# Two dense-adjacency graph layers, each with residual and layer normalisation

A Trainium2 kernel in raw Bass, and a series of changes to it. Each change is traced through the code, then its result is given.

The adjacency is processed in four quarters of 1024 output rows, first for layer 0 and then for layer 1, and each quarter runs through 32 blocks. The sync engine loads blocks into `raw` and `raw2`, the scalar engine rounds each into `ahi`, the vector engine puts the remainder in `alo`, and the tensor engine accumulates three products per block in each `ps` bank it uses. The work that follows a quarter (dense layers, merge, residual, statistics and normalisation in layer 0; projection, residual, statistics, normalisation and store in layer 1) is placed at fixed block steps of the next quarter; the last quarter of layer 1 has none, and its work comes at the end. Pool raises variances and degrees to the power -0.5. Orders between engines, and the orders within one engine that issue alone does not give, are set by counted semaphores.

## The inputs

The reference program's inputs, by name, type and shape:

~~~text
x: float32 [4096, 128]
adj: float32 [4096, 4096]
L0_gnn_x2: float32 [4096, 128]
L0_gnn_eps1: float32 [1]
L0_gnn_eps2: float32 [1]
L0_gnn_W1: float32 [3, 128, 128]
L0_gnn_b1: float32 [3, 128]
L0_gnn_W2: float32 [3, 128, 128]
L0_gnn_b2: float32 [3, 128]
L0_gnn_Wm: float32 [128, 256]
L0_gnn_bm: float32 [128]
L1_gnn_W: float32 [128, 128]
L1_gnn_b: float32 [128]
~~~

## The kernel

This version passes the check below.

~~~python
from contextlib import ExitStack
import concourse.bass as bass
from concourse import mybir
F32 = mybir.dt.float32
F32R = mybir.dt.float32r
ALU = mybir.AluOpType
ACT = mybir.ActivationFunctionType
P = 128
N = 4096
QUARTERS = 4
QW = N // QUARTERS
KB = QW // P
HB = KB // 2
JB = N // P
PAIRS = JB // 2
CW = 512
CH = QW // CW
M = 2 * CH
LAYERS = 3
RAW = 4
RAW2 = 4
SPLIT = 4
LN_EPS = 1e-5
TINY = 1.1754944e-38
W1_AT = 0
W2_AT = W1_AT + LAYERS * P
WM_AT = W2_AT + LAYERS * P
WO_AT = WM_AT + 2 * P
BM_AT = WO_AT + P
BO_AT = BM_AT + P
B1_AT = BO_AT + P
B2_AT = B1_AT + LAYERS
EPS_AT = B2_AT + LAYERS
PARAMS = EPS_AT + 2
PE_DENSE = ({3: 0, 5: 1, 8: 2}, {1: 0, 3: 1, 5: 2})
PE_MERGE = (10, 7)
PE_PROJECT = 1
ACT_EVACUATE = 2
ACT_RELU = tuple({k + SPLIT: l for k, l in plan.items()} for plan in PE_DENSE)
DVE_RESIDUAL = tuple(k + SPLIT for k in PE_MERGE)
STATISTICS = (2, 4)
TB = 32
GROUPS = P // TB
DVE_AGGREGATE = tuple(k + 1 + KB // s for k, s in zip(DVE_RESIDUAL, STATISTICS))
DVE_TURN = (5, 4)
DVE_BASE = (10, 7)
DVE_SHIFT = tuple(k + 2 for k in DVE_AGGREGATE)
ACT_NORM = (22, 18)
ACT_COPY_AY = 1
DVE_MAKE_Y = (KB + 4, 2 * KB + 4, 3 * KB + 4, 22)
ACT_ROUND_Y = tuple(k + 1 for k in DVE_MAKE_Y)
DVE_SPLIT_Y = tuple(k + 2 for k in DVE_MAKE_Y)
AHEAD = 3
DVE_RESIDUAL2 = PE_PROJECT + SPLIT
DVE_STATISTICS2 = DVE_RESIDUAL2 + KB
DVE_AGGREGATE2 = DVE_STATISTICS2 + KB // 2
DVE_SHIFT2 = DVE_AGGREGATE2 + 3
ACT_NORM2 = DVE_SHIFT2 + 2
X_PIECES = [(0, 0, 2), (0, 2, 4), (0, 4, KB), (1, 0, KB), (2, 0, KB), (3, 0, KB)]
X_PIECE_AT = {KB * q + k: i for i, (q, k, _) in enumerate(X_PIECES)}
X_AFTER = {1: 1, 3: 2, 7: 3, 12: 4, 20: 5}
def build(nc, a_t, x12, params, out):
    with ExitStack() as ctx:
        def sb(name, shape, dt=F32):
            return ctx.enter_context(nc.sbuf_tensor(name, shape, dt))
        def sem(name):
            return ctx.enter_context(nc.semaphore(name))
        x1hi = sb("x1hi", [P, QUARTERS, QW], F32R)
        x1lo = sb("x1lo", [P, QUARTERS, QW], F32R)
        with ExitStack() as first_use:
            x2s = first_use.enter_context(nc.sbuf_tensor("x2s", [P, QUARTERS, 2, QW], F32R))
            hlo = first_use.enter_context(nc.sbuf_tensor("hlo", [P, M, CW], F32R))
        raw2 = sb("raw2", [P, RAW2, 2, QW])
        yt = sb("yt", [P, KB, P])
        outn = sb("outn", [P, QW])
        x2hi, x2lo = x2s[:, :, 0, :], x2s[:, :, 1, :]
        xn = sb("xn", [P, QUARTERS, QW])
        raw = sb("raw", [P, RAW, 2, QW])
        ahi = sb("ahi", [P, SPLIT, QW], F32R)
        alo = sb("alo", [P, SPLIT, QW], F32R)
        h = sb("h", [P, M, CW])
        hhi = sb("hhi", [P, M, CW], F32R)
        rowsum = sb("rowsum", [P, QW])
        rowsum_all = sb("rowsum_all", [P, QW])
        turned = sb("turned", [P, QW])
        partial = sb("partial", [P, QW // TB])
        own = sb("own", [P, QW // TB])
        degree = sb("degree", [P, KB])
        my_group = sb("my_group", [P, QW // TB])
        same_place = sb("same_place", [P, P])
        xb = sb("xb", [P, KB, P])
        z = sb("z", [P, KB, P])
        par = sb("par", [P, PARAMS])
        whi = sb("whi", [P, WM_AT], F32R)
        wlo = sb("wlo", [P, WM_AT], F32R)
        gain = sb("gain", [P, 2])
        identity = sb("identity", [P, P])
        halves = sb("halves", [P, KB])
        stats = sb("stats", [P, KB, 6])
        mv = sb("mv", [P, KB, 2])
        vareps = sb("vareps", [P, KB])
        rstd = sb("rstd", [P, KB])
        nshift = sb("nshift", [P, KB])
        degc = sb("degc", [P, KB])
        degpos = sb("degpos", [P, KB])
        degpow = sb("degpow", [P, KB])
        dall = sb("dall", [P, QUARTERS, KB])
        ps = [ctx.enter_context(nc.psum_tensor(f"ps{i}", [P, CW], F32)) for i in range(M)]
        pd = ctx.enter_context(nc.psum_tensor("pd", [P, M, CW], F32))
        merged = pd[:, 0:2, :].rearrange("p c (k d) -> p (c k) d", d=P)
        totals = pd[:, 2, 0:QW // TB]
        params_in = sem("params_in")
        x_in = [sem(f"x_in{i}") for i in range(len(X_PIECES))]
        half_in = [sem(f"half_in{c}") for c in range(CH)]
        even_in = [None] + [sem(f"even_in{p}") for p in range(1, RAW)]
        raw_in = [sem(f"raw_in{i}") for i in range(RAW)]
        raw2_in = [sem(f"raw2_in{i}") for i in range(RAW2)]
        x_hi = sem("x_hi")
        x_split = sem("x_split")
        hi_ready = sem("hi_ready")
        lo_ready = sem("lo_ready")
        hi_half = sem("hi_half")
        lo_half = sem("lo_half")
        rowsum_step = sem("rowsum_step")
        raw_used = sem("raw_used")
        block_used = sem("block_used")
        ax_done = sem("ax_done")
        h_ready = sem("h_ready")
        hhi_ready = sem("hhi_ready")
        hlo_ready = sem("hlo_ready")
        dense_done = sem("dense_done")
        merge_done = sem("merge_done")
        xb_step = sem("xb_step")
        xb_ready = sem("xb_ready")
        turned_ready = sem("turned_ready")
        partial_ready = sem("partial_ready")
        own_ready = sem("own_ready")
        degree_ready = sem("degree_ready")
        deg_ready = sem("deg_ready")
        z_ready = sem("z_ready")
        stats_step = sem("stats_step")
        stats_ready = sem("stats_ready")
        var_ready = sem("var_ready")
        rstd_ready = sem("rstd_ready")
        norm_ready = sem("norm_ready")
        xn_ready = sem("xn_ready")
        degpow_ready = sem("degpow_ready")
        d_ready = sem("d_ready")
        yt_ready = sem("yt_ready")
        yhi_ready = sem("yhi_ready")
        base_ready = sem("base_ready")
        y_ready = sem("y_ready")
        identity_added = sem("identity_added")
        ay_done = sem("ay_done")
        ay_copied = sem("ay_copied")
        project_done = sem("project_done")
        out_ready = sem("out_ready")
        out_written = sem("out_written")
        half_written = sem("half_written")
        const_step = sem("const_step")
        const_ready = sem("const_ready")
        gain_ready = sem("gain_ready")
        whi_ready = sem("whi_ready")
        wlo_ready = sem("wlo_ready")
        as_f32 = lambda ap: ap.bitcast(F32)
        def wait(eng, s, value):
            if not isinstance(value, int) or value > 0:
                eng.wait_ge(s, value)
        x_hi_parts = (x1hi, x2hi)
        x_lo_parts = (x1lo, x2lo)
        block_of = lambda t, j: t[:, j // KB, (j % KB) * P:(j % KB + 1) * P]
        def raw_tile(layer, n):
            p = n // 2
            if layer == 0:
                return raw[:, p % RAW, n % 2, :]
            p %= RAW + RAW2
            return raw[:, p, n % 2, :] if p < RAW else raw2[:, p - RAW, n % 2, :]
        def wait_raw1(eng, q, n):
            s, turn = n // 2 % (RAW + RAW2), n // 2 // (RAW + RAW2)
            per_quarter = 16 * PAIRS // (RAW + RAW2)
            if s < RAW:
                eng.wait_ge(raw_in[s], q * per_quarter + 16 * (QUARTERS * PAIRS // RAW + turn + 1))
            else:
                eng.wait_ge(raw2_in[s - RAW], q * per_quarter + 16 * (turn + 1))
        def identities(q, n):
            return q * KB + min(max(n - q * KB + 1, 0), KB)
        def bias_rows(at):
            return par[:, at:at + P].rearrange("p (o d) -> p o d", o=1).to_broadcast([P, KB, P])
        def quarter(t, q):
            if isinstance(q, int):
                return t[:, q, :].rearrange("p (k d) -> p k d", d=P)
            return t[:, bass.ds(q, 1), :].rearrange("p o (k d) -> p (o k) d", d=P)
        block = ctx.enter_context(nc.Block())
        @block.sync
        def _(sp):
            def load_x(i):
                q, k0, k1 = X_PIECES[i]
                if q == 2:
                    sp.wait_ge(x_split, 2 * 3)
                if q == 3:
                    sp.wait_ge(x_split, 2 * 4)
                place = 2 * (q % 2)
                sp.dma_start(xn[:, place:place + 2, k0 * P:k1 * P],
                             x12[q][:, :, k0 * P:k1 * P]).then_inc(x_in[i], 16)
            load_x(0)
            for c in range(CH):
                cols = slice(c * CW, (c + 1) * CW)
                sp.dma_start(raw[:, 0, 0, cols], a_t[0][:, 0, cols]).then_inc(half_in[c], 16)
            sp.dma_start(raw[:, 0, 1], a_t[0][:, 1]).then_inc(raw_in[0], 16)
            load_x(1)
            for p in range(1, RAW):
                sp.dma_start(raw[:, p, 0], a_t[p][:, 0]).then_inc(even_in[p], 16)
                sp.dma_start(raw[:, p, 1], a_t[p][:, 1]).then_inc(raw_in[p], 16)
                if p in (1, 3):
                    load_x(2 + p // 2)
            sp.dma_start(par[:, :], params).then_inc(params_in, 16)
            def load(dst, p):
                src = a_t[p] if isinstance(p, int) else a_t[bass.ds(p, 1)].rearrange("o p t i -> (o p) t i")
                return sp.dma_start(dst, src)
            def load0(g, s):
                sp.wait_ge(raw_used, g * RAW + (s + 1 - RAW))
                load(raw[:, s], g * RAW + s).then_inc(raw_in[s], 16)
            def load2(g):
                sp.wait_ge(block_used, (QUARTERS - 1) * JB + (g + 1) * KB)
                load(raw2[:, g], RAW + g).then_inc(raw2_in[g], 16)
            groups = QUARTERS * PAIRS // RAW
            for g in (1, 2):
                for s in range(RAW):
                    load0(g, s)
                load_x(3 + g)
            with sp.Fori(3, groups - 1) as g:
                for s in range(RAW):
                    load0(g, s)
            load2(0)
            for s in range(RAW):
                load0(groups - 1, s)
                if s == 1:
                    load2(1)
            for s in range(RAW):
                sp.wait_ge(raw_used, groups * RAW + s + 1 - RAW)
                load(raw[:, s], s).then_inc(raw_in[s], 16)
                if s == 0:
                    load2(2)
            load2(3)
            with sp.Fori(1, groups * RAW // (RAW + RAW2)) as g:
                for s in range(RAW + RAW2):
                    sp.wait_ge(lo_ready, g * (2 * (RAW + RAW2)) + (QUARTERS * JB + 2 * (s + 1 - RAW - RAW2)))
                    dst, landed = (raw[:, s], raw_in[s]) if s < RAW else (raw2[:, s - RAW], raw2_in[s - RAW])
                    load(dst, g * (RAW + RAW2) + s).then_inc(landed, 16)
        @block.tensor
        def _(pe):
            def products(q, layer, n, stationary, first_wait):
                at = q * JB + (layer * QUARTERS * JB + n + 1)
                banks = [(b, c) for b in range(len(stationary)) for c in range(CH)]
                hi = [ahi[:, n % SPLIT, c * CW:(c + 1) * CW] for c in range(CH)]
                lo = [alo[:, n % SPLIT, c * CW:(c + 1) * CW] for c in range(CH)]
                first = isinstance(at, int) and at == 1
                if not first:
                    wait(pe, hi_ready, at)
                    wait(pe, lo_ready, at)
                if n in (0, JB - 1):
                    order = [(b, c, k) for b, c in banks for k in range(3)]
                else:
                    order = [(b, c, k) for b in range(len(stationary)) for k in range(3) for c in range(CH)]
                for b, c, k in order:
                    whi, wlo = stationary[b]
                    w, a = ((whi, hi), (whi, lo), (wlo, hi))[k]
                    bank = b * CH + c
                    if n == 0 and k == 0:
                        first_wait(bank)
                        if first and b == 0:
                            pe.wait_ge(lo_half if c == 0 else lo_ready, 1)
                    mm = pe.matmul(ps[bank][:, :], block_of(w, n), a[c],
                                   start=(n == 0 and k == 0), stop=(n == JB - 1 and k == 2))
                    if n == JB - 1 and k == 2 and (b, c) != banks[-1]:
                        mm.then_inc(ay_done if layer else ax_done, 1)
                mm.then_inc(block_used, 1)
            def dense(q, l, plan):
                for m in range(M):
                    if plan == 0:
                        wait(pe, hlo_ready, q * (LAYERS * M) + (M * l + m + 1))
                        passes = ((whi, hhi), (whi, hlo), (wlo, hhi))
                    else:
                        wait(pe, h_ready, q * (4 * M) + (M * l + m + 1))
                        passes = ((par, h),)
                    at = (W1_AT, W2_AT)[m // CH] + l * P
                    for k, (w, a) in enumerate(passes):
                        mm = pe.matmul(pd[:, m, :], w[:, at:at + P], a[:, m, :], start=(k == 0),
                                       stop=(k == len(passes) - 1))
                    mm.then_inc(dense_done, 1)
            def merge(q):
                wait(pe, h_ready, q * (4 * M) + 4 * M)
                wait(pe, partial_ready, q + 1)
                pe.matmul(totals, same_place[:, :], partial[:, :], start=True, stop=True, skip_group_check=True)
                for k in range(KB):
                    for b in range(2):
                        mm = pe.matmul(merged[:, k, :], h[:, CH * b + k // 4, (k % 4) * P:(k % 4 + 1) * P],
                                       par[:, WM_AT + b * P:WM_AT + (b + 1) * P],
                                       start=(k % 4 == 0 and b == 0), stop=(k % 4 == 3 and b == 1),
                                       skip_group_check=True)
                mm.then_inc(merge_done, 1)
            def mlp_step(q, n, plan):
                if n in PE_DENSE[plan]:
                    if n == min(PE_DENSE[plan]):
                        wait(pe, raw_used, q * PAIRS + PAIRS)
                        wait(pe, z_ready, q)
                        wait(pe, deg_ready, 2 * q)
                    dense(q, PE_DENSE[plan][n], plan)
                if n == PE_MERGE[plan]:
                    merge(q)
            def layer0_quarter(q, before):
                def empty(bank):
                    if before is not None:
                        wait(pe, h_ready, before * (4 * M) + (bank + 1))
                for n in range(JB):
                    if before is None and n in X_PIECE_AT:
                        pe.wait_ge(x_split, 2 * (X_PIECE_AT[n] + 1))
                    products(q, 0, n, ((x1hi, x1lo), (x2hi, x2lo)), empty)
                    if before is not None:
                        mlp_step(before, n, 0)
            def project(q, chunks=CH, blocks=range(KB)):
                wait(pe, ay_copied, q * CH + chunks)
                pe.wait_ge(z_ready, q + QUARTERS)
                for k in blocks:
                    mm = pe.matmul(merged[:, k, :], h[:, k // 4, (k % 4) * P:(k % 4 + 1) * P],
                                   par[:, WO_AT:WO_AT + P], start=(k % 4 == 0), stop=(k % 4 == 3),
                                   skip_group_check=True)
                mm.then_inc(project_done, 1)
            def last_products(q):
                for c in range(CH):
                    for n in range(JB - SPLIT, JB):
                        if c == 0:
                            pe.wait_ge(hi_ready, (QUARTERS + q) * JB + n + 1)
                            pe.wait_ge(lo_ready, (QUARTERS + q) * JB + n + 1)
                        for k, (w, a) in enumerate(((x1hi, ahi), (x1hi, alo), (x1lo, ahi))):
                            mm = pe.matmul(ps[c][:, :], block_of(w, n), a[:, n % SPLIT, c * CW:(c + 1) * CW],
                                           start=False, stop=(n == JB - 1 and k == 2))
                        if c == CH - 1:
                            mm.then_inc(block_used, 1)
                            if n == JB - SPLIT + 1:
                                project(q, 1, range(KB // CH))
                    if c < CH - 1:
                        mm.then_inc(ay_done, 1)
            def layer1_quarter(q, before):
                def empty(bank):
                    if before is None:
                        wait(pe, h_ready, (QUARTERS - 1) * 4 * M + bank + 1)
                    else:
                        wait(pe, ay_copied, before * CH + (bank + 1))
                last = isinstance(q, int) and q == QUARTERS - 1
                for n in range(JB - SPLIT if last else JB):
                    if before is None and n % KB == 0:
                        pe.wait_ge(y_ready, n // KB + 1)
                    products(q, 1, n, ((x1hi, x1lo),), empty)
                    if before is None:
                        mlp_step(QUARTERS - 1, n, 1)
                    elif n == PE_PROJECT:
                        project(before)
                if last:
                    last_products(q)
            layer0_quarter(0, None)
            pe.wait_ge(const_ready, 2 + GROUPS)
            pe.wait_ge(params_in, 16)
            pe.wait_ge(wlo_ready, 1)
            with pe.Fori(1, QUARTERS) as q:
                layer0_quarter(q, q - 1)
            layer1_quarter(0, None)
            with pe.Fori(1, QUARTERS - 1) as q:
                layer1_quarter(q, q - 1)
            layer1_quarter(QUARTERS - 1, QUARTERS - 2)
            project(QUARTERS - 1, CH, range(KB // CH, KB))
        @block.scalar
        def _(act):
            def round_x(i):
                q, k0, k1 = X_PIECES[i]
                act.wait_ge(x_in[i], 16)
                for b in range(2):
                    act.activation(x_hi_parts[b][:, q, k0 * P:k1 * P], xn[:, 2 * (q % 2) + b, k0 * P:k1 * P],
                                   ACT.Copy).then_inc(x_hi, 1)
            def round_a(q, layer, n):
                p = n // 2
                if layer == 0:
                    start = isinstance(q, int) and q == 0 and p < RAW
                    if start and n == 0:
                        for c in range(CH):
                            act.wait_ge(half_in[c], 16)
                            act.activation(ahi[:, 0, c * CW:(c + 1) * CW], raw[:, 0, 0, c * CW:(c + 1) * CW],
                                           ACT.Copy).then_inc((hi_half, hi_ready)[c], 1)
                        return
                    if start and n % 2 == 0:
                        act.wait_ge(even_in[p], 16)
                    elif n % 2 == 0 or start:
                        act.wait_ge(raw_in[p % RAW], q * (16 * PAIRS // RAW) + 16 * (p // RAW + 1))
                else:
                    if n % 2 == 0:
                        wait_raw1(act, q, n)
                    if n // KB == q:
                        act.wait_ge(identity_added, identities(q, n))
                wait(act, block_used, q * JB + (layer * QUARTERS * JB + n + 1 - SPLIT))
                act.activation(ahi[:, n % SPLIT, :], raw_tile(layer, n), ACT.Copy).then_inc(hi_ready, 1)
            def round_h(q, l, m):
                wait(act, h_ready, q * (4 * M) + (M * l + m + 1))
                act.activation(hhi[:, m, :], h[:, m, :], ACT.Copy).then_inc(hhi_ready, 1)
            def evacuate(q):
                for m in range(M):
                    if m < M - 1:
                        wait(act, ax_done, q * (M - 1) + (m + 1))
                    else:
                        wait(act, block_used, q * JB + JB)
                    act.activation(h[:, m, :], ps[m][:, :], ACT.Identity,
                                   scale=gain[:, m // CH:m // CH + 1]).then_inc(h_ready, 1)
            def relu(q, l, plan):
                for m in range(M):
                    wait(act, dense_done, q * (LAYERS * M) + (M * l + m + 1))
                    at = (B1_AT, B2_AT)[m // CH] + l
                    act.activation(h[:, m, :], pd[:, m, :], ACT.Relu,
                                   bias=par[:, at:at + 1]).then_inc(h_ready, 1)
                    if plan == 0 and l < LAYERS - 1:
                        round_h(q, l + 1, m)
            def normalise(done, dst, ready, blocks):
                wait(act, norm_ready, done)
                for k in blocks:
                    i = act.activation(dst(k), z[:, k, :], ACT.Identity,
                                       scale=rstd[:, k:k + 1], bias=nshift[:, k:k + 1])
                    if k % HB == HB - 1:
                        i.then_inc(ready, 1)
            def mlp_step(q, n, plan):
                if n == ACT_EVACUATE:
                    evacuate(q)
                if plan == 0 and n in (ACT_EVACUATE + 1, ACT_EVACUATE + 2):
                    for m in range(CH):
                        round_h(q, 0, CH * (n - ACT_EVACUATE - 1) + m)
                if n in ACT_RELU[plan]:
                    relu(q, ACT_RELU[plan][n], plan)
                at, size = ACT_NORM[plan], 2
                if at <= n < at + KB // size:
                    if isinstance(q, int):
                        to = lambda k: xn[:, q, k * P:(k + 1) * P]
                    else:
                        to = lambda k: xn[:, bass.ds(q, 1), k * P:(k + 1) * P].rearrange("p o d -> p (o d)")
                    normalise(q + 1, to, xn_ready, range(size * (n - at), size * (n - at + 1)))
            def round_y(g):
                act.wait_ge(yt_ready, g + 1)
                act.wait_ge(block_used, (QUARTERS - 1) * JB + KB * (g + 1))
                act.activation(x1hi[:, g, :], yt[:, :, :].rearrange("p k d -> p (k d)"),
                               ACT.Copy).then_inc(yhi_ready, 1)
            def copy_ay(q):
                for c in range(CH):
                    if c < CH - 1:
                        wait(act, ay_done, q * (CH - 1) + (c + 1))
                    else:
                        wait(act, block_used, q * JB + (QUARTERS * JB + JB))
                    act.activation(h[:, c, :], ps[c][:, :], ACT.Copy).then_inc(ay_copied, 1)
            to_outn = lambda k: outn[:, k * P:(k + 1) * P]
            def finish(q, k):
                if k == 0:
                    wait(act, out_written, q * 16)
                normalise(q + (QUARTERS + 1), to_outn, out_ready, (k, k + 1))
            def store(q):
                wait(act, out_ready, q * 2 + 2)
                act.dma_start(out[q], outn[:, :]).then_inc(out_written, 16)
            def layer0_quarter(q, before):
                for n in range(JB):
                    round_a(q, 0, n)
                    if before is not None:
                        mlp_step(before, n, 0)
                    elif n in X_AFTER:
                        round_x(X_AFTER[n])
                    if q is QUARTERS - 1 and n in ACT_ROUND_Y[:QUARTERS - 1]:
                        round_y(ACT_ROUND_Y.index(n))
            def layer1_quarter(q, before):
                for n in range(JB):
                    round_a(q, 1, n)
                    if before is None:
                        mlp_step(QUARTERS - 1, n, 1)
                        if n == ACT_ROUND_Y[QUARTERS - 1]:
                            round_y(QUARTERS - 1)
                    else:
                        if n == ACT_COPY_AY:
                            copy_ay(before)
                        if ACT_NORM2 <= n < ACT_NORM2 + KB // 2:
                            finish(before, 2 * (n - ACT_NORM2))
                        if n == ACT_NORM2 + KB // 2:
                            store(before)
            round_x(0)
            layer0_quarter(0, None)
            act.wait_ge(params_in, 16)
            act.wait_ge(gain_ready, 1)
            act.activation(whi[:, :], par[:, 0:WM_AT], ACT.Copy).then_inc(whi_ready, 1)
            with act.Fori(1, QUARTERS - 1) as q:
                layer0_quarter(q, q - 1)
            layer0_quarter(QUARTERS - 1, QUARTERS - 2)
            layer1_quarter(0, None)
            for q in range(1, QUARTERS):
                layer1_quarter(q, q - 1)
            last = QUARTERS - 1
            copy_ay(last)
            act.wait_ge(out_written, 16 * last)
            normalise(QUARTERS + last + 1, to_outn, out_ready, range(0, HB))
            act.wait_ge(out_ready, 2 * last + 1)
            act.dma_start(out[last][:, 0:CW], outn[:, 0:CW]).then_inc(out_written, 16)
            act.wait_ge(out_ready, 2 * last + 2)
            act.dma_start(out[last][:, CW:QW], outn[:, CW:QW]).then_inc(half_written, 16)
            act.wait_ge(out_written, 16 * QUARTERS)
            act.wait_ge(half_written, 16)
        @block.vector
        def _(dve):
            def split_x(i):
                q, k0, k1 = X_PIECES[i]
                for b in range(2):
                    dve.wait_ge(x_hi, 2 * i + b + 1)
                    dve.tensor_tensor(x_lo_parts[b][:, q, k0 * P:k1 * P], xn[:, 2 * (q % 2) + b, k0 * P:k1 * P],
                                      as_f32(x_hi_parts[b][:, q, k0 * P:k1 * P]), ALU.subtract).then_inc(x_split, 1)
            def split_a(q, layer, n):
                if layer == 0 and n == 0 and isinstance(q, int) and q == 0:
                    for c in range(CH):
                        dve.wait_ge((hi_half, hi_ready)[c], 1)
                        dve.tensor_tensor(alo[:, 0, c * CW:(c + 1) * CW], raw[:, 0, 0, c * CW:(c + 1) * CW],
                                          as_f32(ahi[:, 0, c * CW:(c + 1) * CW]),
                                          ALU.subtract).then_inc((lo_half, lo_ready)[c], 1)
                    return
                wait(dve, hi_ready, q * JB + (layer * QUARTERS * JB + n + 1))
                dve.tensor_tensor(alo[:, n % SPLIT, :], raw_tile(layer, n),
                                  as_f32(ahi[:, n % SPLIT, :]), ALU.subtract).then_inc(lo_ready, 1)
            def sum_rows(q, n):
                tile = raw_tile(0, n)
                if n == 1:
                    wait(dve, raw_used, q * PAIRS)
                    dve.tensor_tensor(rowsum[:, :], raw[:, 0, 0, :], tile, ALU.add).then_inc(raw_used, 1)
                elif n % 2 == 0 and n:
                    wait(dve, raw_used, q * PAIRS + n // 2)
                    dve.tensor_tensor(rowsum[:, :], rowsum[:, :], tile, ALU.add).then_inc(rowsum_step, 1)
                elif n % 2:
                    wait(dve, rowsum_step, q * (PAIRS - 1) + n // 2)
                    to = rowsum_all if n == JB - 1 else rowsum
                    dve.tensor_tensor(to[:, :], rowsum[:, :], tile, ALU.add).then_inc(raw_used, 1)
            def split_h(q, l, m):
                wait(dve, hhi_ready, q * (LAYERS * M) + (M * l + m + 1))
                dve.tensor_tensor(hlo[:, m, :], h[:, m, :], as_f32(hhi[:, m, :]),
                                  ALU.subtract).then_inc(hlo_ready, 1)
            def residual_base(q):
                dve.tensor_tensor(xb[:, :, :], as_f32(quarter(x1hi, q)), as_f32(quarter(x1lo, q)),
                                  ALU.add).then_inc(xb_step, 1)
            def residual_bias(q):
                wait(dve, xb_step, q + 1)
                dve.tensor_tensor(xb[:, :, :], xb[:, :, :], bias_rows(BM_AT), ALU.add).then_inc(xb_ready, 1)
            def residual(q):
                wait(dve, merge_done, q + 1)
                wait(dve, xb_ready, q + 1)
                wait(dve, xn_ready, q * 2)
                dve.tensor_tensor(z[:, :, :], merged, xb[:, :, :], ALU.add).then_inc(z_ready, 1)
            def turn_rowsums(q):
                wait(dve, raw_used, q * PAIRS + PAIRS)
                dve.transpose(turned[:, :], rowsum_all[:, :]).then_inc(turned_ready, 1)
            def add_turned(q):
                wait(dve, turned_ready, q + 1)
                dve.tensor_reduce(partial[:, :], turned[:, :].rearrange("p (b r) -> p b r", r=TB),
                                  mybir.AxisListType.X, ALU.add).then_inc(partial_ready, 1)
            def degrees(q):
                dve.tensor_tensor(own[:, :], totals, my_group[:, :], ALU.mult).then_inc(own_ready, 1)
                wait(dve, own_ready, q + 1)
                dve.tensor_reduce(degree[:, :], own[:, :].rearrange("p (k g) -> p k g", g=GROUPS),
                                  mybir.AxisListType.X, ALU.add).then_inc(degree_ready, 1)
                wait(dve, degree_ready, q + 1)
                dve.tensor_scalar(degc[:, :], degree[:, :], 1.0, TINY, ALU.add, ALU.max).then_inc(deg_ready, 1)
                dve.tensor_scalar(degpos[:, :], degree[:, :], 1.0, 0.0, ALU.add, ALU.is_gt).then_inc(deg_ready, 1)
            def degree_factors(q):
                wait(dve, degpow_ready, q + 1)
                wait(dve, deg_ready, q * 2 + 2)
                to = dall[:, q, :] if isinstance(q, int) else dall[:, bass.ds(q, 1), :].rearrange("p o k -> p (o k)")
                dve.tensor_tensor(to, degpow[:, :], degpos[:, :], ALU.mult).then_inc(d_ready, 1)
            def statistics(done, blocks):
                if blocks[0] == 0:
                    wait(dve, z_ready, done)
                for i in blocks:
                    dve.bn_stats(stats[:, i, :], z[:, i, :]).then_inc(stats_step, 1)
            def statistics_taken(done):
                wait(dve, stats_step, done)
            def aggregate(blocks=range(KB), last=None):
                for k in blocks:
                    i = dve.bn_aggr(mv[:, k, :], stats[:, k, :])
                    if k == (blocks[-1] if last is None else last):
                        i.then_inc(stats_ready, 1)
            def variances(done, r=slice(0, KB)):
                wait(dve, stats_ready, done)
                dve.tensor_scalar(vareps[:, r], mv[:, r, 1], LN_EPS, None, ALU.add).then_inc(var_ready, 1)
            def shifts(done, r=slice(0, KB)):
                wait(dve, rstd_ready, done)
                dve.scalar_tensor_tensor(out=nshift[:, r], in0=mv[:, r, 0], scalar=-1.0, in1=rstd[:, r],
                                         op0=ALU.mult, op1=ALU.mult).then_inc(norm_ready, 1)
            def mlp_step(q, n, plan):
                if plan == 0:
                    if n in (ACT_EVACUATE + 1, ACT_EVACUATE + 2):
                        for m in range(CH):
                            split_h(q, 0, CH * (n - ACT_EVACUATE - 1) + m)
                    if n in ACT_RELU[0] and ACT_RELU[0][n] < LAYERS - 1:
                        for m in range(M):
                            split_h(q, ACT_RELU[0][n] + 1, m)
                if n == DVE_TURN[plan]:
                    turn_rowsums(q)
                if n == DVE_TURN[plan] + 1:
                    add_turned(q)
                if n == DVE_BASE[plan]:
                    residual_base(q)
                if n == DVE_BASE[plan] + 1:
                    residual_bias(q)
                at, size = DVE_RESIDUAL[plan] + 1, STATISTICS[plan]
                if n == at - 1:
                    residual(q)
                if n == at:
                    degrees(q)
                if at <= n < at + KB // size:
                    statistics(q + 1, range(size * (n - at), size * (n - at + 1)))
                if n == DVE_AGGREGATE[plan]:
                    aggregate()
                    variances(q + 1)
                if n == DVE_SHIFT[plan]:
                    shifts(q + 1)
                    degree_factors(q)
            def make_y(g):
                dve.wait_ge(xn_ready, 2 * (g + 1))
                dve.wait_ge(d_ready, g + 1)
                if g:
                    dve.wait_ge(yhi_ready, g)
                else:
                    dve.wait_ge(dense_done, (QUARTERS - 1) * LAYERS * M)
                d = dall[:, g, :].rearrange("p (k o) -> p k o", o=1).to_broadcast([P, KB, P])
                dve.tensor_tensor(yt[:, :, :], quarter(xn, g), d, ALU.mult).then_inc(yt_ready, 1)
            def split_y(g):
                dve.wait_ge(yhi_ready, g + 1)
                dve.tensor_tensor(quarter(x1lo, g), yt[:, :, :], as_f32(quarter(x1hi, g)),
                                  ALU.subtract).then_inc(y_ready, 1)
                dve.tensor_tensor(quarter(xn, g), quarter(xn, g), bias_rows(BO_AT), ALU.add).then_inc(base_ready, 1)
            def y_step(n, quarters):
                for g in quarters:
                    if n == DVE_MAKE_Y[g]:
                        make_y(g)
                    if n == DVE_SPLIT_Y[g]:
                        split_y(g)
            def add_identity(q, n):
                wait_raw1(dve, q, n)
                k = n % KB
                square = raw_tile(1, n)[:, k * P:(k + 1) * P]
                dve.tensor_tensor(square, square, identity[:, :], ALU.add).then_inc(identity_added, 1)
            def residual2(q, half, blocks, whole):
                if blocks[0] == half * HB:
                    dve.wait_ge(project_done, q + (1 + half))
                    dve.wait_ge(base_ready, q + 1)
                    dve.wait_ge(xn_ready, 2 * QUARTERS)
                    wait(dve, out_ready, q * 2)
                for k in blocks:
                    i = dve.scalar_tensor_tensor(out=z[:, k, :], in0=merged[:, k, :], scalar=dall[:, q, k:k + 1],
                                                 in1=xn[:, q, k * P:(k + 1) * P], op0=ALU.mult, op1=ALU.add)
                    if k == whole:
                        i.then_inc(z_ready, 1)
            def finish_step(q, n):
                if 0 <= n - DVE_RESIDUAL2 < KB:
                    k = n - DVE_RESIDUAL2
                    residual2(q, 0, (k,), KB - 1)
                if 0 <= n - DVE_STATISTICS2 < KB // 2:
                    k = 2 * (n - DVE_STATISTICS2)
                    statistics(q + (QUARTERS + 1), (k, k + 1))
                if 0 <= n - DVE_AGGREGATE2 < 2:
                    half = n - DVE_AGGREGATE2
                    aggregate(range(half * HB, (half + 1) * HB), KB - 1)
                    if half:
                        variances(q + (QUARTERS + 1))
                if n == DVE_SHIFT2:
                    shifts(q + (QUARTERS + 1))
            def layer0_quarter(q, before):
                for n in range(JB):
                    if before is not None and n == DVE_AGGREGATE[0]:
                        statistics_taken(before * KB + KB)
                    split_a(q, 0, n)
                    sum_rows(q, n)
                    if before is not None:
                        mlp_step(before, n, 0)
                    elif n in X_AFTER:
                        split_x(X_AFTER[n])
                    if q is QUARTERS - 1:
                        y_step(n, range(QUARTERS - 1))
                        if n + AHEAD >= JB:
                            add_identity(0, n + AHEAD - JB)
            def layer1_quarter(q, before):
                for n in range(JB):
                    if before is None and n == DVE_AGGREGATE[1]:
                        statistics_taken(QUARTERS * KB)
                    elif before is not None and n == DVE_AGGREGATE2:
                        statistics_taken((before + QUARTERS + 1) * KB)
                    split_a(q, 1, n)
                    if before is None:
                        mlp_step(QUARTERS - 1, n, 1)
                        y_step(n, (QUARTERS - 1,))
                    else:
                        finish_step(before, n)
                    if (n + AHEAD) // KB == q:
                        add_identity(q, n + AHEAD)
            split_x(0)
            layer0_quarter(0, None)
            dve.wait_ge(const_ready, 2 + GROUPS)
            dve.wait_ge(params_in, 16)
            dve.tensor_scalar(gain[:, :], par[:, EPS_AT:EPS_AT + 2], 1.0, 1.0, ALU.add, ALU.add).then_inc(gain_ready, 1)
            dve.wait_ge(whi_ready, 1)
            dve.tensor_tensor(wlo[:, :], par[:, 0:WM_AT], as_f32(whi[:, :]), ALU.subtract).then_inc(wlo_ready, 1)
            with dve.Fori(1, QUARTERS - 1) as q:
                layer0_quarter(q, q - 1)
            layer0_quarter(QUARTERS - 1, QUARTERS - 2)
            layer1_quarter(0, None)
            for q in range(1, QUARTERS):
                layer1_quarter(q, q - 1)
            last = QUARTERS - 1
            halves_of = [range(half * HB, (half + 1) * HB) for half in range(2)]
            for half, blocks in enumerate(halves_of):
                residual2(last, half, blocks, blocks[-1])
                if half:
                    shifts(2 * QUARTERS, slice(0, HB))
                dve.wait_ge(z_ready, QUARTERS + last + 1 + half)
                for k in blocks:
                    dve.bn_stats(stats[:, k, :], z[:, k, :]).then_inc(stats_step, 1)
                statistics_taken((QUARTERS + last) * KB + (half + 1) * HB)
                aggregate(blocks)
                variances(2 * QUARTERS + half, slice(half * HB, (half + 1) * HB))
            dve.wait_ge(rstd_ready, 2 * QUARTERS + 1)
            dve.wait_ge(out_ready, 2 * last + 1)
            for k in blocks:
                i = dve.tensor_scalar(outn[:, k * P:(k + 1) * P], z[:, k, :], mv[:, k, 0:1], rstd[:, k:k + 1],
                                      ALU.subtract, ALU.mult)
            i.then_inc(out_ready, 1)
        @block.gpsimd
        def _(pool):
            def degree_power(q):
                wait(pool, deg_ready, q * 2 + 2)
                pool.tensor_tensor(degpow[:, :], degc[:, :], halves[:, :], ALU.pow).then_inc(degpow_ready, 1)
            def norm_power(done, r=slice(0, KB)):
                wait(pool, var_ready, done)
                pool.tensor_tensor(rstd[:, r], vareps[:, r], halves[:, r], ALU.pow).then_inc(rstd_ready, 1)
            pool.memset(halves[:, :], -0.5).then_inc(const_ready, 1)
            pool.memset(identity[:, :], 0.0).then_inc(const_step, 1)
            pool.wait_ge(const_step, 1)
            pool.affine_select(out=identity[:, :], in_=identity[:, :], compare_op=ALU.not_equal, fill=1.0,
                               base=0, pattern=[[-1, P]], channel_multiplier=1).then_inc(const_ready, 1)
            pool.memset(same_place[:, :], 0.0).then_inc(const_step, 1)
            pool.memset(my_group[:, :], 0.0).then_inc(const_step, 1)
            pool.wait_ge(const_step, 3)
            place = same_place[:, :].rearrange("p (g c) -> p g c", c=TB)
            for g in range(GROUPS):
                pool.affine_select(out=place, in_=place, compare_op=ALU.not_equal, fill=1.0, base=-TB * g,
                                   pattern=[[0, GROUPS], [-1, TB]], channel_multiplier=1).then_inc(const_step, 1)
                pool.wait_ge(const_step, g + 4)
            of_group = my_group[:, :].rearrange("p (k g) -> p k g", g=GROUPS)
            for g in range(GROUPS):
                pool.memset(of_group[g * TB:(g + 1) * TB, :, g], 1.0).then_inc(const_ready, 1)
            pool.wait_ge(const_ready, 2 + GROUPS)
            with pool.Fori(0, QUARTERS) as q:
                degree_power(q)
                norm_power(q + 1)
            for q in range(QUARTERS - 1):
                norm_power(q + QUARTERS + 1)
            for half in range(2):
                norm_power(2 * QUARTERS + half, slice(half * HB, (half + 1) * HB))
_OUT = (N, P)
def kernel(**inputs):
    import numpy as np
    import concourse.bacc as bacc
    from concourse.bass_utils import run_bass_kernel_spmd
    x = {k: np.asarray(v) for k, v in inputs.items()}
    a = x["adj"].reshape(QUARTERS, P, KB, QUARTERS, P, KB // 2, 2)
    a_t = np.ascontiguousarray(a.transpose(0, 3, 5, 4, 6, 2, 1)).reshape(QUARTERS * PAIRS, P, 2, QW)
    def layers(w):
        return w.transpose(2, 0, 1).reshape(P, LAYERS * P)
    rows = lambda v: np.broadcast_to(v.reshape(1, -1), (P, v.size))
    params = np.ascontiguousarray(np.concatenate([
        layers(x["L0_gnn_W1"]), layers(x["L0_gnn_W2"]),
        x["L0_gnn_Wm"].reshape(P, 2, P).transpose(2, 1, 0).reshape(P, 2 * P),
        x["L1_gnn_W"].T, rows(x["L0_gnn_bm"]), rows(x["L1_gnn_b"]),
        x["L0_gnn_b1"].T, x["L0_gnn_b2"].T, rows(x["L0_gnn_eps1"]), rows(x["L0_gnn_eps2"]),
    ], axis=1))
    arrays = {
        "a_t": a_t,
        "x12": np.ascontiguousarray(np.stack([x["x"].reshape(QUARTERS, P, QW),
                                              x["L0_gnn_x2"].reshape(QUARTERS, P, QW)], axis=2)),
        "params": params,
    }
    nc = bacc.Bacc("TRN2", target_bir_lowering=False, num_devices=1)
    aps = [nc.dram_tensor(k, v.shape, F32, kind="ExternalInput").ap() for k, v in arrays.items()]
    out = nc.dram_tensor("out", (QUARTERS, P, QW), F32, kind="ExternalOutput").ap()
    build(nc, *aps, out)
    r = run_bass_kernel_spmd(nc, [arrays], core_ids=[0])
    return r.results[0]["out"].reshape(_OUT)
~~~

## The check

Each version is built for the chip and then run in the instruction-level simulator with its race detector on. The run must end, and the outputs must be finite and agree with the reference within bounds. A version can fail by a data race (a PSUM bank conflict among them), a semaphore race, a deadlock, NaN or inf, wrong values, a read of memory that it has not written, or a refusal by the build. The simulator fills memory that was never written with NaN and refuses most reads of bytes that still belong to an earlier tile.

## Change 1, to the kernel above

~~~diff
--- before.py
+++ after.py
@@ -53,8 +53,9 @@
 AHEAD = 3
 DVE_RESIDUAL2 = PE_PROJECT + SPLIT
 DVE_STATISTICS2 = DVE_RESIDUAL2 + KB
-DVE_AGGREGATE2 = DVE_STATISTICS2 + KB // 2
-DVE_SHIFT2 = DVE_AGGREGATE2 + 3
+ACT_SQUARES = DVE_STATISTICS2 + 1
+DVE_VARIANCE2 = ACT_SQUARES + KB // 2 + 1
+DVE_SHIFT2 = DVE_VARIANCE2 + 2
 ACT_NORM2 = DVE_SHIFT2 + 2
 X_PIECES = [(0, 0, 2), (0, 2, 4), (0, 4, KB), (1, 0, KB), (2, 0, KB), (3, 0, KB)]
 X_PIECE_AT = {KB * q + k: i for i, (q, k, _) in enumerate(X_PIECES)}
@@ -101,6 +102,10 @@
         vareps = sb("vareps", [P, KB])
         rstd = sb("rstd", [P, KB])
         nshift = sb("nshift", [P, KB])
+        zsum = sb("zsum", [P, KB])
+        nmean = sb("nmean", [P, KB])
+        squares = sb("squares", [P, KB])
+        squared = sb("squared", [P, P])
         degc = sb("degc", [P, KB])
         degpos = sb("degpos", [P, KB])
         degpow = sb("degpow", [P, KB])
@@ -140,6 +145,9 @@
         z_ready = sem("z_ready")
         stats_step = sem("stats_step")
         stats_ready = sem("stats_ready")
+        zsum_ready = sem("zsum_ready")
+        nmean_ready = sem("nmean_ready")
+        squares_ready = sem("squares_ready")
         var_ready = sem("var_ready")
         rstd_ready = sem("rstd_ready")
         norm_ready = sem("norm_ready")
@@ -451,6 +459,11 @@
                     else:
                         wait(act, block_used, q * JB + (QUARTERS * JB + JB))
                     act.activation(h[:, c, :], ps[c][:, :], ACT.Copy).then_inc(ay_copied, 1)
+            def square(q, blocks):
+                wait(act, nmean_ready, q + 1)
+                for k in blocks:
+                    act.activation(squared[:, :], z[:, k, :], ACT.Square, bias=nmean[:, k:k + 1],
+                                   accum_out=squares[:, k:k + 1]).then_inc(squares_ready, 1)
             to_outn = lambda k: outn[:, k * P:(k + 1) * P]
             def finish(q, k):
                 if k == 0:
@@ -478,6 +491,9 @@
                     else:
                         if n == ACT_COPY_AY:
                             copy_ay(before)
+                        if ACT_SQUARES <= n < ACT_SQUARES + KB // 2:
+                            k = 2 * (n - ACT_SQUARES)
+                            square(before, (k, k + 1))
                         if ACT_NORM2 <= n < ACT_NORM2 + KB // 2:
                             finish(before, 2 * (n - ACT_NORM2))
                         if n == ACT_NORM2 + KB // 2:
@@ -581,8 +597,8 @@
                     i = dve.bn_aggr(mv[:, k, :], stats[:, k, :])
                     if k == (blocks[-1] if last is None else last):
                         i.then_inc(stats_ready, 1)
-            def variances(done, r=slice(0, KB)):
-                wait(dve, stats_ready, done)
+            def variances(aggregated, r=slice(0, KB)):
+                wait(dve, stats_ready, aggregated)
                 dve.tensor_scalar(vareps[:, r], mv[:, r, 1], LN_EPS, None, ALU.add).then_inc(var_ready, 1)
             def shifts(done, r=slice(0, KB)):
                 wait(dve, rstd_ready, done)
@@ -650,23 +666,25 @@
                     wait(dve, out_ready, q * 2)
                 for k in blocks:
                     i = dve.scalar_tensor_tensor(out=z[:, k, :], in0=merged[:, k, :], scalar=dall[:, q, k:k + 1],
-                                                 in1=xn[:, q, k * P:(k + 1) * P], op0=ALU.mult, op1=ALU.add)
+                                                 in1=xn[:, q, k * P:(k + 1) * P], op0=ALU.mult, op1=ALU.add,
+                                                 accum_out=zsum[:, k:k + 1])
                     if k == whole:
                         i.then_inc(z_ready, 1)
             def finish_step(q, n):
                 if 0 <= n - DVE_RESIDUAL2 < KB:
                     k = n - DVE_RESIDUAL2
                     residual2(q, 0, (k,), KB - 1)
-                if 0 <= n - DVE_STATISTICS2 < KB // 2:
-                    k = 2 * (n - DVE_STATISTICS2)
-                    statistics(q + (QUARTERS + 1), (k, k + 1))
-                if 0 <= n - DVE_AGGREGATE2 < 2:
-                    half = n - DVE_AGGREGATE2
-                    aggregate(range(half * HB, (half + 1) * HB), KB - 1)
-                    if half:
-                        variances(q + (QUARTERS + 1))
+                if n == DVE_STATISTICS2:
+                    wait(dve, z_ready, q + (QUARTERS + 1))
+                    dve.tensor_scalar(nmean[:, :], zsum[:, :], -1.0 / P, None, ALU.mult).then_inc(nmean_ready, 1)
+                if n == DVE_VARIANCE2:
+                    wait(dve, squares_ready, (q + 1) * KB)
+                    dve.tensor_scalar(vareps[:, :], squares[:, :], 1.0 / P, LN_EPS,
+                                      ALU.mult, ALU.add).then_inc(var_ready, 1)
                 if n == DVE_SHIFT2:
-                    shifts(q + (QUARTERS + 1))
+                    wait(dve, rstd_ready, q + (QUARTERS + 1))
+                    wait(dve, nmean_ready, q + 1)
+                    dve.tensor_tensor(nshift[:, :], nmean[:, :], rstd[:, :], ALU.mult).then_inc(norm_ready, 1)
             def layer0_quarter(q, before):
                 for n in range(JB):
                     if before is not None and n == DVE_AGGREGATE[0]:
@@ -685,8 +703,6 @@
                 for n in range(JB):
                     if before is None and n == DVE_AGGREGATE[1]:
                         statistics_taken(QUARTERS * KB)
-                    elif before is not None and n == DVE_AGGREGATE2:
-                        statistics_taken((before + QUARTERS + 1) * KB)
                     split_a(q, 1, n)
                     if before is None:
                         mlp_step(QUARTERS - 1, n, 1)
@@ -717,9 +733,9 @@
                 dve.wait_ge(z_ready, QUARTERS + last + 1 + half)
                 for k in blocks:
                     dve.bn_stats(stats[:, k, :], z[:, k, :]).then_inc(stats_step, 1)
-                statistics_taken((QUARTERS + last) * KB + (half + 1) * HB)
+                statistics_taken(QUARTERS * KB + (half + 1) * HB)
                 aggregate(blocks)
-                variances(2 * QUARTERS + half, slice(half * HB, (half + 1) * HB))
+                variances(QUARTERS + 1 + half, slice(half * HB, (half + 1) * HB))
             dve.wait_ge(rstd_ready, 2 * QUARTERS + 1)
             dve.wait_ge(out_ready, 2 * last + 1)
             for k in blocks:
~~~

The change computes the second layer's mean and variance for all but the final quarter from `zsum`, accumulated in `residual2`, and from `squares`, accumulated by `square` on the scalar engine, instead of `bn_stats` and `bn_aggr`. Two things are to be checked: whether successive writes of `squared` in `square` are ordered, and whether the final quarter's thresholds on `stats_step` and `stats_ready` equal the increments made by then.

`square(0, (0, 1))` is issued at step 14 of `layer1_quarter(1, 0)`. Its one wait, `wait(act, nmean_ready, q + 1)`, is raised by the vector engine and stands ahead of the loop. The loop issues two activations; both have `squared[:, :]` as output, all 128 columns, and each adds 1 to `squares_ready`. That semaphore is awaited by the vector engine, in `wait(dve, squares_ready, (q + 1) * KB)`; the scalar engine waits on nothing between block 0 and block 1. The Trainium skill's ScalarE page states that back-to-back ACTIVATEs overlap by about 93 ns, so issue order does not show the first write finished. The two writes are unordered.

The thresholds are exact. Layer 0 gives `stats_step` 4 × 8 = 32 and `stats_ready` 4, and `finish_step` now adds none. The final halves bring them to 36 and 40, and to 5 and 6, as waited for.

No instruction reads `squared`, so a chip's outputs would not be harmed. The race detector's rule is broken all the same, by block 1's write of `squared`.

Verdict: it fails with a data race.

Result: the version failed with a data race.

~~~text
RaceCondition: Single-core race (core 0)
WRITE(squared) without proper synchronization with prior op WRITE(squared) which is Activation instruction #328, but this WRITE is only synchronized with Activation instructions through #326.
Prior Instruction I-3069 : ACT Activation wait:S[nmean_ready]>=1 out=[dt.float32@squared_set:[[128, 128], [1, 128]], dt.float32@squares_set:[[8, 128], [1, 1]]] in=[dt.float32@z_set:[[1024, 128], [1, 128]], dt.float32@nmean_set:[[8, 128], [1, 1]], 1, 0] func=ActivationFunctionType.Square  update:S[squares_ready]++1
Current Instruction I-3070 : ACT Activation out=[dt.float32@squared_set:[[128, 128], [1, 128]], dt.float32@squares_set+1:[[8, 128], [1, 1]]] in=[dt.float32@z_set+128:[[1024, 128], [1, 128]], dt.float32@nmean_set+1:[[8, 128], [1, 1]], 1, 0] func=ActivationFunctionType.Square  update:S[squares_ready]++1
~~~

## Change 2, to the kernel above

~~~diff
--- before.py
+++ after.py
@@ -371,10 +371,10 @@
             project(QUARTERS - 1, CH, range(KB // CH, KB))
         @block.scalar
         def _(act):
-            def round_x(i):
+            def round_x(i, pair=(0, 1)):
                 q, k0, k1 = X_PIECES[i]
                 act.wait_ge(x_in[i], 16)
-                for b in range(2):
+                for b in pair:
                     act.activation(x_hi_parts[b][:, q, k0 * P:k1 * P], xn[:, 2 * (q % 2) + b, k0 * P:k1 * P],
                                    ACT.Copy).then_inc(x_hi, 1)
             def round_a(q, layer, n):
@@ -386,6 +386,8 @@
                             act.wait_ge(half_in[c], 16)
                             act.activation(ahi[:, 0, c * CW:(c + 1) * CW], raw[:, 0, 0, c * CW:(c + 1) * CW],
                                            ACT.Copy).then_inc((hi_half, hi_ready)[c], 1)
+                            if c == 0:
+                                round_x(0, (1,))
                         return
                     if start and n % 2 == 0:
                         act.wait_ge(even_in[p], 16)
~~~

The change gives `round_x` an argument `pair` that selects which parts it rounds, and calls `round_x(0, (1,))` in `round_a` between the two halves of the first tile. Two things are to be checked: whether each `x_hi` threshold in `split_x` is reached only by the rounding it stands for, and whether every write of the first piece of `x2hi` is ordered against that piece's readers.

The scalar stream still opens with `round_x(0)`, whose default `pair=(0, 1)` rounds both parts and brings `x_hi` to 2. `round_a(0, 0, 0)` then issues `round_x(0, (1,))` after its first half, which makes 3. `split_x(1)` waits for `2 * i + b + 1` = 3 before it reads the second piece of `x1hi`, yet `round_x(1)` supplies counts 4 and 5. That threshold is reached one rounding early.

At the second place, the first piece of `x2hi`, inside `x2s`, is written twice by the scalar engine. Between the writes that engine waits on `half_in[0]` and `x_in[0]`, both raised by loads. Neither depends on the first rounding, so only issue order separates the two writes. Nor does a wait hold the second behind `split_x(0)`, which reads the piece once `x_hi` is 2.

The rewrite is met first: `split_x(1)` follows `split_a(0, 0, 1)`, which waits for `hi_ready` 2, raised by an activation issued after the rewrite. The rewrite repeats the same values; the shifted count is what could harm a chip. The two writes of `x2s` race.

Verdict: it fails with a data race.

Result: the version failed with a data race.

~~~text
RaceCondition: Single-core race (core 0)
WRITE(x2s) without proper synchronization with prior op WRITE(x2s) which is Activation instruction #2, but this WRITE is only synchronized with Activation instructions through #0.
Prior Instruction I-2283 : ACT Activation out=[dt.float32r@x2s_set:[[8192, 128], [1, 256]]] in=[dt.float32@xn_set+1024:[[4096, 128], [1, 256]], 0, 1, 0] func=ActivationFunctionType.Copy  update:S[x_hi]++1
Current Instruction I-2287 : ACT Activation wait:S[x_in0]>=16 out=[dt.float32r@x2s_set:[[8192, 128], [1, 256]]] in=[dt.float32@xn_set+1024:[[4096, 128], [1, 256]], 0, 1, 0] func=ActivationFunctionType.Copy  update:S[x_hi]++1
~~~

## Change 3, to the kernel above

~~~diff
--- before.py
+++ after.py
@@ -685,8 +685,6 @@
                 for n in range(JB):
                     if before is None and n == DVE_AGGREGATE[1]:
                         statistics_taken(QUARTERS * KB)
-                    elif before is not None and n == DVE_AGGREGATE2:
-                        statistics_taken((before + QUARTERS + 1) * KB)
                     split_a(q, 1, n)
                     if before is None:
                         mlp_step(QUARTERS - 1, n, 1)
@@ -717,9 +715,9 @@
                 dve.wait_ge(z_ready, QUARTERS + last + 1 + half)
                 for k in blocks:
                     dve.bn_stats(stats[:, k, :], z[:, k, :]).then_inc(stats_step, 1)
-                statistics_taken((QUARTERS + last) * KB + (half + 1) * HB)
+                statistics_taken(QUARTERS * KB + (half + 1) * HB)
                 aggregate(blocks)
-                variances(2 * QUARTERS + half, slice(half * HB, (half + 1) * HB))
+                variances(QUARTERS + 1 + half, slice(half * HB, (half + 1) * HB))
             dve.wait_ge(rstd_ready, 2 * QUARTERS + 1)
             dve.wait_ge(out_ready, 2 * last + 1)
             for k in blocks:
~~~

The change removes the `statistics_taken` wait at `DVE_AGGREGATE2` from `layer1_quarter` and lowers the final quarter's thresholds on `stats_step` and `stats_ready`. Two things are to be checked: whether `aggregate` in `finish_step` reads `stats` only after the `bn_stats` writes are complete, and whether the final quarter's thresholds equal the increments of `stats_step` and `stats_ready` made by then.

`finish_step` still issues `bn_stats` for blocks 0 and 1 at step 13, up to 6 and 7 at step 16, and `aggregate` over blocks 0 to 3 at step 17. In `layer1_quarter(1, 0)` the vector engine's waits between them are those of `split_a` on `hi_ready`. The one at step 17 follows `round_a`'s wait for `block_used` 174, which is block 13, whose products waited for `lo_ready` 174, the `split_a` of step 13. That subtraction is issued just ahead of block 0's `bn_stats`, so the chain stops one instruction short. The Trainium skill's VectorE page says the DRAIN does not make a same-engine read after write safe. `aggregate` reads `stats` unordered.

In the final quarter `stats_step` starts at 32 + 24 = 56 against thresholds 36 and 40, and `stats_ready` at 4 + 3 = 7 against 5 and 6. These waits are already met, so `variances` reads `mv` straight behind `bn_aggr`: a second fault. `layer1_quarter(1, 0)` is issued earlier, so its race on `stats` is met first.

Verdict: it fails with a data race.

Result: the version failed with a data race.

~~~text
RaceCondition: Single-core race (core 0)
READ(stats) without proper synchronization with prior op WRITE(stats) which is DVE instruction #498, but this READ is only synchronized with DVE instructions through #497.
Prior Instruction I-4292 : DVE BNStats wait:S[z_ready]>=5 out=[dt.float32@stats_set:[[48, 128], [1, 6]]] in=[dt.float32@z_set:[[1024, 128], [1, 128]]]  update:S[stats_step]++1
Current Instruction I-4308 : DVE BNStatsAggregate out=[dt.float32@mv_set:[[16, 128], [1, 2]]] in=[dt.float32@stats_set:[[48, 128], [1, 6]]] 
~~~
